# A change to a kernel

A Trainium2 kernel in raw Bass. Each change is traced through the code before it is run; then its result is given, and at the end why.

## The inputs

From the reference program:

~~~python
kernel_name = 'mk_xattn_ffn_d1_seqx_r4_2ba1f2'
~~~

The reference program's inputs, by name, type and shape:

~~~text
x: float32 [8, 512, 256]
ctx_1024: float32 [8, 64, 256]
L0_ffn_w1: float32 [1024, 256]
L0_ffn_b1: float32 [1024]
L0_ffn_w2: float32 [256, 1024]
L0_ffn_b2: float32 [256]
~~~

## The kernel

This version passes the check below. Parts that the changes do not touch are left out, as marked.

~~~python
import math
import concourse.bass as bass
from concourse import mybir
from contextlib import ExitStack
BIG = 1e30
B, T, D = 8, 512, 256
I = 64
HID = 1024
P = 128
W = 64
CH = T // W
HR = I // 2
SLOTS = HR + CH
TW = 32
NC = T // TW
NQ = P // TW
NU = 2 * NC
EW = 2 * TW + 1
KH = D // P
EPS = 1e-5
LOADS = 4
CL = NC // LOADS
UL = 2 * CL
NG = NU // 4
QUADS = T // P
# ... lines 26 to 32 stand in the diff
WARM = (10, 7, 2)
QMAX, QMIN = 127.0, -128.0
def align_ffn_kernel(nc: bass.Bass, x, ctx_in, w1, b1, w2, b2, out):
# ... lines 36 to 39 left out
    x_v = x.rearrange("(q h) (c w) d -> q h w c d", h=2, w=TW)
    ctx_v = ctx_in.rearrange("(q h) i d -> (h i) q d", h=2)
    with ExitStack() as ctx:
        def sb(name, shape, dt=f32):
            return ctx.enter_context(nc.sbuf_tensor(name, shape, dt))
        def bank(name, shape, dt=f32):
            return ctx.enter_context(nc.psum_tensor(name, shape, dt))
        def sem(name):
            return ctx.enter_context(nc.semaphore(name))
        X = sb("X", [P, NU, D])
# ... lines 50 to 55 left out
        centred_sum = sb("centred_sum", [P, NU])
        std = sb("std", [P, NU])
        var_eps = sb("var_eps", [P, NU])
        rstd = sb("rstd", [P, NU])
        bb_part = sb("bb_part", [P, NU])
        bb = sb("bb", [P, NU])
        lengths = sb("lengths", [P, 2, UL, I])
        S = sb("S", [P, NQ, D])
        S_hi = sb("S_hi", [P, NQ, D], bf16)
        S_mid = sb("S_mid", [P, NQ, D], bf16)
        S_lo = sb("S_lo", [P, NQ, D], bf16)
        Sc = sb("Sc", [P, NQ, D])
        S_r1 = Sc
# ... lines 69 to 74 stand in the diff
        norms = sb("norms", [P, 2, UL, I])
        mirrored = sb("mirrored", [P, 2, UL, HR])
        E = sb("E", [P, SLOTS, EW])
        Dm = sb("Dm", [P, SLOTS, W + 1])
        M = sb("M", [P, SLOTS, W + 1])
        R = sb("R", [P, SLOTS + 1, W + 1])
        carry = sb("carry", [P, SLOTS + 1])
        init0 = sb("init0", [P, 1])
        NL = sb("NL", [P, SLOTS, W + 1], bf16)
        A = sb("A", [P, SLOTS, W], bf16)
        code = sb("code", [P, SLOTS, W], bf16)
        Y = sb("Y", [P, SLOTS, W + 1], bf16)
        enter = sb("enter", [P, 2, W + 1], bf16)
        bcarry = sb("bcarry", [P, SLOTS + 1], bf16)
        first_of = sb("first_of", [P, P // CH])
        upper_of = sb("upper_of", [P, CH + 1, NQ, 2])
        lower_of = sb("lower_of", [P, CH + 1, NQ, 2])
        half_of = sb("half_of", [P, NQ, 2 * CH])
        batch_of_u = sb("batch_of_u", [P, NQ, 2, CH])
        column_batch = sb("column_batch", [P, 2, 2, CH])
        first = sb("first", [P, 1])
# ... lines 96 to 112 stand in the diff
        meet_min = sb("meet_min", [P, W])
        meet_over = sb("meet_over", [P, W])
        meet_cost = sb("meet_cost", [P, W])
        meet_at = sb("meet_at", [P, W])
        best = sb("best", [P, 1])
        best_at = sb("best_at", [P, 1])
        bests = sb("bests", [P, 2, 2 * 2 * CH])
        bests_T = sb("bests_T", [P, 2, 2 * 2 * CH])
# ... lines 121 to 127 stand in the diff
        w1_raw = sb("w1_raw", [P, NH, D])
        w2_raw = sb("w2_raw", [P, OT, HID])
        w_int = sb("w_int", [P, 2, NH * D], i16)
        w1_q = w1_raw[:, :, :].rearrange("p n d -> p (n d)").bitcast(bf16)[:, 0:NH * D].rearrange(
            "p (n d) -> p n d", d=D)
        w2_q = w2_raw[:, :, :].rearrange("p n d -> p (n d)").bitcast(bf16)[:, 0:OT * HID].rearrange(
# ... lines 134 to 137 left out
        b1_int = sb("b1_int", [P, NH], i16)
        b1_q = sb("b1_q", [P, NH])
        b1_s = sb("b1_s", [P, NH])
        b2_raw = sb("b2_raw", [1, D])
        b2_int = sb("b2_int", [1, D], i16)
        b2_q = sb("b2_q", [1, D])
        b2_rows = sb("b2_rows", [P, D], bf16)
# ... lines 145 to 168 left out
        turn_banks = [bank01[0], bank01[1], flat4.bitcast(f32), bank5]
        x_in = [sem(f"x_in{k}") for k in range(LOADS)]
# ... lines 171 to 176 stand in the diff
        path_in = [sem(f"path_in{k}") for k in range(QUADS)]
        out_stored = [[sem(f"out_stored{a}{h}") for h in range(2)] for a in range(2)]
        ident_made = sem("ident_made")
        table_ready = sem("table_ready")
        pool_const = sem("pool_const")
        moments_made = sem("moments_made")
        spread_order = sem("spread_order")
# ... lines 184 to 187 left out
        ctx_split = sem("ctx_split")
        ctx_rest = sem("ctx_rest")
        w_clip = sem("w_clip")
        b_clip = sem("b_clip")
        dve_order = sem("dve_order")
        var_ready = sem("var_ready")
        ctx_centred = sem("ctx_centred")
        ctx_len_ready = sem("ctx_len_ready")
        step_done = sem("step_done")
        back_done = sem("back_done")
        cells_done = sem("cells_done")
# ... lines 199 to 208 left out
        w_rounded = sem("w_rounded")
        wT_copied = sem("wT_copied")
# ... lines 211 to 222 left out
        def tile_of(k, j):
            return NC * (j // CL) + CL * k + j % CL
# ... lines 225 to 229 left out
        path_dram = [nc.dram_tensor(f"path_dram{e}", (P, SLOTS, W), bf16) for e in range(2)]
# ... lines 231 to 234 left out
        def load_path(queue, k, h, e, cc):
            c = CQ * QUAD_ORDER[k] + cc
            row, slot = (CH * h + c, c) if e == 0 else (2 * CH + CH * h + CH - 1 - c, c + 1)
            src = bass.AP(path_dram[e], (row * SLOTS + slot) * W, [[W, HR], [TW * SLOTS * W, NQ], [1, W]])
# ... lines 239 to 254 stand in the diff
            sp.dma_start(b2_raw[:, :], b2.rearrange("(o d) -> o d", o=1)).then_inc(w_loaded, 16)
            sp.dma_start(b1_raw[:, :], b1.rearrange("(p n) -> p n", n=NH)).then_inc(w_loaded, 16)
            sp.wait_ge(moments_made, NU)
            for g in range(NG):
# ... lines 259 to 270 stand in the diff
            for k in range(QUADS):
                if k == 2:
                    sp.wait_ge(path_out[INNER + 1], 32)
# ... lines 274 to 281 left out
            for a in range(2):
                for h in range(2):
                    sp.wait_ge(out_stored[a][h], 16 * 2 * (NG // 2))
        @block.gpsimd
        def _(pool):
            nc.gpsimd.memset(ident[:, :], 0.0).then_inc(ident_made, 1)
# ... lines 288 to 293 stand in the diff
            pool.wait_ge(masks_made, 6)
            nc.gpsimd.affine_select(out=first_of[:, :], in_=first_of[:, :], compare_op=ALU.not_equal, fill=1.0, base=0,
                                    pattern=[[-CH, P // CH]], channel_multiplier=1).then_inc(masks_made, 1)
            nc.gpsimd.affine_select(out=upper_of[:, 0:CH, :, :], in_=upper_of[:, 0:CH, :, :], compare_op=ALU.not_equal,
# ... lines 298 to 302 left out
            nc.gpsimd.affine_select(out=half_of[:, :, :], in_=half_of[:, :, :], compare_op=ALU.not_equal, fill=1.0,
                                    base=-2 * CH, pattern=[[-TW, NQ], [-1, 2 * CH]],
                                    channel_multiplier=1).then_inc(masks_made, 1)
            nc.gpsimd.affine_select(out=batch_of_u[:, :, :, :], in_=batch_of_u[:, :, :, :], compare_op=ALU.not_equal,
                                    fill=1.0, base=-CH, pattern=[[-TW, NQ], [-2 * CH, 2], [-1, CH]],
                                    channel_multiplier=1).then_inc(masks_made, 1)
# ... lines 309 to 316 stand in the diff
                                    base=0, pattern=[[-1, P]], channel_multiplier=1).then_inc(pool_const, 1)
            nc.gpsimd.memset(Dm[:, 0, 0:1], 0.0).then_inc(pool_const, 1)
            nc.gpsimd.memset(Dm[:, 1:SLOTS, 0:1], 0.0).then_inc(pool_const, 1)
            nc.gpsimd.memset(M[:, :, 0:1], BIG).then_inc(pool_const, 1)
            nc.gpsimd.memset(R[:, 0, :], BIG).then_inc(pool_const, 1)
            nc.gpsimd.memset(R[:, 1, 0:1], BIG).then_inc(pool_const, 1)
            nc.gpsimd.memset(NL[:, :, 0:1], 0.0).then_inc(pool_const, 1)
# ... lines 324 to 330 stand in the diff
                us = slice(UL * k, UL * k + UL)
                pool.wait_ge(moments_made, UL * (k + 1))
                nc.gpsimd.tensor_tensor(mean_gap[:, us], stats[:, us, 1], stats[:, us, 4],
# ... lines 334 to 358 stand in the diff
                    pool.wait_ge(prods_made, 4 * (k - 1))
                nc.gpsimd.tensor_tensor(
                    lengths[:, k % 2, :, :].rearrange("p (h c) i -> p h c i", h=2),
# ... lines 362 to 385 stand in the diff
                halves = (norms[:, k % 2, :, 0:HR], mirrored[:, k % 2, :, :])
                for e in range(2):
                    act.wait_ge(prods_made, 4 * k + 3 + e)
                    nc.scalar.activation(halves[e], halves[e], ACT.Relu).then_inc(clamped, 1)
                act.wait_ge(pool_const, 3)
                for e in range(2):
                    act.wait_ge(clamped, 2 * k + e + 1)
                    n0 = CL * k if e == 0 else NC - CL - CL * k
                    dst = bass.AP(E, 2 * CH * e + n0 * (TW + 1), [[SLOTS * EW, P], [CH, 2], [TW + 1, CL], [EW, HR]])
                    nc.scalar.activation(dst, halves[e].rearrange("p (h c) i -> p h c i", h=2), ACT.Sqrt).then_inc(rooted, 1)
# ... lines 396 to 401 stand in the diff
                n = k * (UL // 2) + j
                act.wait_ge(xT_done, n + 1)
                if k >= 2 and j == 0:
# ... lines 405 to 410 stand in the diff
                for e in range(2):
                    rows = src[:, :, 0:HR] if e == 0 else src[:, :, I - 1:HR - 1:-1]
                    nc.scalar.activation(ST[:, 2 * b:2 * b + 2, :, :, HR * e:HR * e + HR].rearrange("p q k h i -> p (q k h) i"),
                                         rows, ACT.Copy).then_inc(ctxT_copied, 1)
            act.wait_ge(aa_done, 1)
# ... lines 416 to 438 stand in the diff
            nc.scalar.activation(w_int[:, 1, :], w2_raw[:, :, :].rearrange("p n d -> p (n d)"), ACT.Copy,
# ... lines 440 to 447 stand in the diff
                if n < NH // 2:
                    dst = w1T[:, :, 2 * n * P:2 * n * P + 2 * P].rearrange("p k (m n) -> p m k n", m=2)
                    src = src.rearrange("p (m k n) -> p m k n", m=2, k=KH)
# ... lines 451 to 457 stand in the diff
            def copy_xqT(g, k):
                if k == 0:
# ... lines 460 to 462 left out
                nc.scalar.activation(xqT[:, g % 2, k, :], bank4[:, k, :], ACT.Copy).then_inc(xqT_copied, 1)
            def round_hidden(g, n):
                act.wait_ge(h_done, NH * g + n + 1)
                if g >= 2 and n == 0:
# ... lines 467 to 475 stand in the diff
            for k in range(2):
                for e in range(2):
# ... lines 478 to 484 stand in the diff
                round_hidden(0, n)
# ... lines 486 to 498 left out
        def _(v):
            own = [0]
            def link(ins):
                own[0] += 1
                ins.then_inc(dve_order, 1)
                v.wait_ge(dve_order, own[0])
            v.wait_ge(ctx_loaded, 16)
            for q in range(NQ):
                nc.vector.bn_stats(ctx_stats[:, q, :], S[:, q, :]).then_inc(dve_order, 1)
            own[0] += NQ
            v.wait_ge(dve_order, own[0])
            for q in range(NQ):
# ... lines 511 to 556 stand in the diff
                    v.wait_ge(rooted, 2 * (k - 1))
                flat = dist_banks[k][:, :, :].rearrange("p a b -> p (a b)").rearrange("p (u i) -> p u i", i=I)
                part = norms[:, k % 2, :, :]
                nc.vector.tensor_tensor(part, flat, rstd[:, UL * k:UL * k + UL].unsqueeze(2).to_broadcast([P, UL, I]),
                                        ALU.mult).then_inc(prods_made, 1)
                v.wait_ge(prods_made, 4 * k + 1)
                v.wait_ge(lengths_made, k + 1)
                for rows in (slice(HR, I), slice(0, HR)):
                    nc.vector.tensor_tensor(part[:, :, rows], part[:, :, rows], lengths[:, k % 2, :, rows],
                                            ALU.add).then_inc(prods_made, 1)
                v.wait_ge(prods_made, 4 * k + 2)
                nc.vector.stream_shuffle(mirrored[:, k % 2, :, :].rearrange("p (h c) i -> p h c i", h=2),
                                         part[:, :, HR:I].rearrange("p (h c) i -> p h c i", h=2)[:, :, ::-1, :],
                                         mirror).then_inc(prods_made, 1)
# ... lines 571 to 574 left out
            def scales(k):
                us = slice(UL * k, UL * k + UL)
                v.wait_ge(std_ready, k + 1)
                nc.vector.reciprocal(rstd[:, us], std[:, us]).then_inc(rstd_ready, 1)
                v.wait_ge(rstd_ready, k + 1)
# ... lines 580 to 589 left out
            def diagonal(s):
                return nc.vector.tensor_tensor(A[:, s, :], R[:, s, W - 1::-1], M[:, s, W:0:-1], ALU.is_le)
            steps = [0]
            scan_at = []
# ... lines 594 to 608 stand in the diff
                        signal(nc.vector.tensor_tensor_scan(R[:, 1, 1:W + 1], M[:, 0, 1:W + 1], Dm[:, 0, 1:W + 1],
                                                            init0[:, :], ALU.min, ALU.add))
                    else:
                        signal(nc.vector.tensor_tensor_scan(R[:, s + 1, :], M[:, s, :], Dm[:, s, :],
# ... lines 613 to 616 left out
            def load_moments(k):
                for j in range(UL):
                    moments(k, j)
# ... lines 620 to 634 stand in the diff
            forward(0, 1)
            to_chunks(SLOTS // 4, SLOTS)
# ... lines 637 to 674 stand in the diff
            def on_path(lo, hi):
                nc.vector.tensor_scalar(A[:, lo:hi, W - 1::-1], Y[:, lo:hi, 0:W], 1.0, None, ALU.is_equal).then_inc(cells_done, 1)
                for_lower = Y[:, hi - 1:lo - 1:-1, 0:W] if lo else Y[:, hi - 1::-1, 0:W]
                nc.vector.tensor_scalar(flags_rev[:, SLOTS - hi:SLOTS - lo, :], for_lower, 1.0, None,
                                        ALU.is_equal).then_inc(cells_done, 1)
# ... lines 680 to 717 left out
            def finish(g, t0, t1):
# ... lines 719 to 723 left out
                nc.vector.scalar_tensor_tensor(
                    out=res[:, g % 2, t0:t1, :].rearrange("p j d -> p (j d)"),
                    in0=bank67[h][:, t0 % 2:t0 % 2 + t1 - t0, :].rearrange("p j d -> p (j d)"),
# ... lines 727 to 747 stand in the diff
                                                 bcarry[:, s + 1:s + 2], ALU.is_le, ALU.add).then_inc(back_done, 1)
                else:
                    nc.vector.tensor_tensor_scan(Y[:, s, :], NL[:, s, :], enter[:, s % 2, :], bcarry[:, s + 1:s + 2],
                                                 ALU.is_lt, ALU.add).then_inc(back_done, 1)
                n += 1
                scan_n = n
# ... lines 754 to 761 stand in the diff
            clip_hidden(0, 0)
# ... lines 763 to 781 left out
        def _(pe):
            pe.wait_ge(ident_made, 2)
            def ctx_T():
                pe.wait_ge(ctx_centred, NQ)
                for b in range(2):
                    flat = bank67[b][:, :, :].rearrange("p j d -> p (j d)")
                    for m in range(4):
                        q, k = 2 * b + m // KH, m % KH
                        mm = nc.tensor.transpose(flat[:, m * P:m * P + P], Sc[:, q, k * P:k * P + P], ident[:, :])
                    mm.then_inc(ctxT_done, 1)
                pe.wait_ge(ctx_len_ready, 1)
                for q in range(NQ):
                    mm = nc.tensor.matmul(bank5[TW * q:TW * q + TW, 0:P], ctx_lens[:, q, :], ident[:, :],
                                          start=True, stop=True)
                mm.then_inc(aa_done, 1)
            def dots(k):
                flat = dist_banks[k][:, :, :].rearrange("p a b -> p (a b)")
                for j in range(UL):
# ... lines 800 to 802 left out
                    for kk in range(KH):
                        for q in range(NQ):
                            mm = nc.tensor.matmul(flat[TW * q:TW * q + TW, j * I:j * I + I],
# ... lines 806 to 815 stand in the diff
                        pe.wait_ge(aa_copied, 2)
# ... lines 817 to 867 left out
            def output(g, part):
# ... lines 869 to 878 left out
                if n0:
# ... lines 880 to 886 stand in the diff
                    nc.tensor.matmul(bank67[0][:, :, :].rearrange("p j d -> p (j d)"), w1T[:, 0, 0:P], w1T[:, 0, 0:512],
# ... lines 888 to 928 left out
~~~

## The check

Each version is built for the chip and then run in the instruction-level simulator with its race detector on. The run must end, and the outputs must be finite and agree with the reference within bounds. A version can fail by a data race, a semaphore race, a deadlock, NaN or inf, wrong values, a read of memory that it has not written, or a refusal by the build. The simulator fills memory that was never written with NaN and refuses most reads of bytes that still belong to an earlier tile. The race detector takes semaphore waits and drains, with what follows from them, as order. Queue order serves between TensorE's matmuls and transposes, except in the row-tile case below; on another engine it does not order a compute instruction's write after an earlier compute instruction's read, whatever the distance. It also counts as data races, when nothing orders them, two engines on one PSUM bank and 32-partition quadrant, reads included; two matmuls from different row tiles of one tiling mode into one bank and quadrant; and two Pool instructions in which different Q7 cores both read or both write the same 16 partitions, the cores being counted from each operand's start partition. A wait on an engine's compute instruction covers its earlier compute instructions. Most reads of SBUF or PSUM bytes last written under another tensor's name are refused, padding included.

## Change 1, to the kernel above

~~~diff
--- before.py
+++ after.py
@@ -26,7 +26,10 @@
 CQ = CH // QUADS
 QUAD_ORDER = (1, 2, 0, 3)
 PIECE_AT = (30, 20, 10, 2, 0)
+ACT_LOADS = 2
+TURNS_FIRST = 3
 INNER = PIECE_AT.index(2)
+SHIFTS = (128.0, 255.0, 127.0, 31.75, 2032.0, -1.0, 1.0)
 NH = HID // P
 OT = D // P
 ACT_ONE, W_ONE = 16.0, 64.0
@@ -69,6 +72,7 @@
         ctx_stats = sb("ctx_stats", [P, NQ, 6])
         ctx_mv = sb("ctx_mv", [P, NQ, 2])
         ctx_len = sb("ctx_len", [P, NQ])
+        ctx_shift = sb("ctx_shift", [P, NQ])
         ctx_lens = sb("ctx_lens", [P, NQ, TW])
         ST = sb("ST", [P, NQ, KH, 2, I])
         aa = sb("aa", [P, 2, I])
@@ -96,17 +100,17 @@
         upper = sb("upper", [P, CH + 1])
         lower = sb("lower", [P, CH + 1])
         is_lower = sb("is_lower", [P, 1])
+        lower_big = sb("lower_big", [P, 1])
+        own_slot = sb("own_slot", [P, CH + 1])
         odd_batch = sb("odd_batch", [P, 1])
         last_row = sb("last_row", [P, CH])
         other = sb("other", [P, 2 * 2 * CH])
         order_raw = sb("order_raw", [P, 3, W], mybir.dt.int32)
         order_low = sb("order_low", [P, 3, W], mybir.dt.int32)
         order = sb("order", [P, 3, W])
-        start_order = sb("start_order", [P, CH + 1, W + 1])
-        start_low = code[:, :, :].rearrange("p s w -> p (s w)").bitcast(f32)[:, 0:(CH + 1) * (W + 1)].rearrange(
-            "p (k w) -> p k w", w=W + 1)
-        meet_rows = lengths[:, :, :, :].rearrange("p a u i -> p (a u i)")[:, 0:CH * (W + 1)].rearrange(
-            "p (k w) -> p k w", w=W + 1)
+        order_back = sb("order_back", [P, W + 1])
+        order_gap = sb("order_gap", [P, W])
+        start_slots = sb("start_slots", [P, CH + 1])
         flags_rev = XT[:, :, :, :, :].rearrange("p a u k d -> p (a u k d)").bitcast(bf16)[:, 0:SLOTS * W].rearrange(
             "p (s w) -> p s w", w=W)
         meet = sb("meet", [P, W + 1])
@@ -121,7 +125,9 @@
         least = sb("least", [P, 1])
         chosen = sb("chosen", [P, 2 * 2 * CH])
         start = sb("start", [P, 1])
+        NL_more = sb("NL_more", [P, CH + 1, W + 1], bf16)
         NL_start = sb("NL_start", [P, CH + 1, W + 1], bf16)
+        shifts = sb("shifts", [P, len(SHIFTS)])
         ident = sb("ident", [P, P])
         table_in = sb("table_in", [P, 1])
         ident_bf = sb("ident_bf", [P, P], bf16)
@@ -171,6 +177,13 @@
         ctx_loaded = sem("ctx_loaded")
         w_loaded = sem("w_loaded")
         masks_made = sem("masks_made")
+        shifts_made = sem("shifts_made")
+        length_order = sem("length_order")
+        cells_early = sem("cells_early")
+        cells_squared = sem("cells_squared")
+        w_shift = sem("w_shift")
+        b_shift = sem("b_shift")
+        ctx_mean = sem("ctx_mean")
         lengths_made = sem("lengths_made")
         x_again = [sem(f"x_again{g}") for g in range(NG)]
         path_out = [sem(f"path_out{p}") for p in range(len(PIECE_AT))]
@@ -239,16 +252,21 @@
             at = I * h + HR * e
             dst = PB[at:at + HR, 2 * k:2 * k + 2, :, :].rearrange("i g t w -> i (g t) w")[:, h:8:2, W * cc:W * cc + W]
             queue.dma_start(dst, src).then_inc(path_in[k], 16)
+        def back_count(lo):
+            return 2 + 4 * (SLOTS - lo) + max(0, SLOTS - max(lo, HR))
+        def load_x(queue, k, h):
+            u0 = tile_of(k, CL * h)
+            for q in range(NQ):
+                queue.dma_start(X[TW * q:TW * q + TW, u0:u0 + CL, :],
+                                x_v[q, h, :, CL * k:CL * k + CL, :]).then_inc(x_in[k], 16)
         block = ctx.enter_context(nc.Block())
         @block.sync
         def _(sp):
             sp.dma_start(S[:, :, :], ctx_v).then_inc(ctx_loaded, 16)
             for k in range(LOADS):
-                for h in range(2):
-                    u0 = tile_of(k, CL * h)
-                    for q in range(NQ):
-                        sp.dma_start(X[TW * q:TW * q + TW, u0:u0 + CL, :],
-                                     x_v[q, h, :, CL * k:CL * k + CL, :]).then_inc(x_in[k], 16)
+                load_x(sp, k, 0)
+                if k >= ACT_LOADS:
+                    load_x(sp, k, 1)
             sp.wait_ge(xT_done, LOADS * UL // 2)
             sp.dma_start(w1_raw[:, :, :], w1.rearrange("(p n) d -> p n d", n=NH)).then_inc(w_loaded, 16)
             sp.dma_start(w2_raw[:, :, :], w2.rearrange("(n p) d -> p n d", p=P)).then_inc(w_loaded, 16)
@@ -259,12 +277,12 @@
                 b, c = batch_of(g, 0), quad_of(g)
                 sp.dma_start(X[:, 4 * g:4 * g + 4, :], tiles_in[:, b:b + 4, c, :]).then_inc(x_again[g], 16)
             for p in range(INNER):
-                sp.wait_ge(cells_done, 2 * p + 2)
+                sp.wait_ge(cells_early, 2 * p + 2)
                 for e in range(2):
                     store_path(sp, p, e)
-            sp.wait_ge(cells_done, 2 * INNER + 1)
+            sp.wait_ge(cells_done, 1)
             store_path(sp, INNER, 0)
-            sp.wait_ge(cells_done, 2 * INNER + 3)
+            sp.wait_ge(cells_done, 3)
             store_path(sp, INNER + 1, 0)
             for p in range(INNER + 1):
                 sp.wait_ge(path_out[p], 32)
@@ -288,6 +306,11 @@
             pool.wait_ge(ident_made, 1)
             nc.gpsimd.affine_select(out=ident[:, :], in_=ident[:, :], compare_op=ALU.not_equal, fill=1.0, base=0,
                                     pattern=[[-1, P]], channel_multiplier=1).then_inc(ident_made, 1)
+            nc.gpsimd.memset(E[:, :, :], 0.0).then_inc(pool_const, 1)
+            nc.gpsimd.memset(ident_bf[:, :], 0.0).then_inc(pool_const, 1)
+            for i, shift in enumerate(SHIFTS):
+                nc.gpsimd.memset(shifts[:, i:i + 1], shift).then_inc(shifts_made, 1)
+            pool.wait_ge(ctx_mean, 1)
             for i, (t, n) in enumerate(((first_of, P // CH), (upper_of, (CH + 1) * NQ * 2), (lower_of, (CH + 1) * NQ * 2),
                                         (half_of, NQ * 2 * CH), (batch_of_u, NQ * 2 * CH), (column_batch, 4 * CH))):
                 nc.gpsimd.memset(bass.AP(t, 0, [[n, P], [1, n]]), 0.0).then_inc(masks_made, 1)
@@ -309,8 +332,6 @@
             nc.gpsimd.memset(column_batch[:, :, 1, :], 1.0).then_inc(masks_made, 1)
             for i, (base, step, chan) in enumerate(((2 ** 13 - 1, -1, -W), (2 ** 13 - W, 1, -W), (W - 1, -1, W))):
                 nc.gpsimd.iota(order_raw[:, i, :], pattern=[[step, W]], base=base, channel_multiplier=chan).then_inc(masks_made, 1)
-            nc.gpsimd.memset(E[:, :, :], 0.0).then_inc(pool_const, 1)
-            nc.gpsimd.memset(ident_bf[:, :], 0.0).then_inc(pool_const, 1)
             pool.wait_ge(pool_const, 2)
             nc.gpsimd.memset(bass.AP(E, HR * EW, [[SLOTS * EW, P], [CH, 4], [TW + 1, NC]]), BIG).then_inc(pool_const, 1)
             nc.gpsimd.affine_select(out=ident_bf[:, :], in_=ident_bf[:, :], compare_op=ALU.not_equal, fill=1.0,
@@ -324,7 +345,7 @@
             nc.gpsimd.memset(NL[:, SLOTS - 1, 1:W + 1], 1.0).then_inc(pool_const, 1)
             nc.gpsimd.memset(enter[:, :, :], 0.0).then_inc(pool_const, 1)
             nc.gpsimd.memset(bcarry[:, :], 0.0).then_inc(pool_const, 1)
-            nc.gpsimd.memset(start_order[:, :, :], 0.0).then_inc(pool_const, 1)
+            nc.gpsimd.memset(order_back[:, W:W + 1], -1.0).then_inc(pool_const, 1)
             nc.gpsimd.memset(b2_rows[:, :], 0.0).then_inc(pool_const, 1)
             nc.gpsimd.memset(ones[:, :], 1.0).then_inc(pool_const, 1)
             def spread_of(k):
@@ -334,25 +355,25 @@
                                         ALU.subtract).then_inc(spread_order, 1)
                 nc.gpsimd.tensor_tensor(half_sums[:, us], stats[:, us, 2], stats[:, us, 5],
                                         ALU.add).then_inc(spread_order, 1)
-                pool.wait_ge(spread_order, 7 * k + 1)
+                pool.wait_ge(spread_order, 5 * k + 1)
                 nc.gpsimd.tensor_scalar(gap_scaled[:, us], mean_gap[:, us], math.sqrt(D) / 2, 0.0, ALU.mult,
                                         ALU.add).then_inc(spread_order, 1)
-                pool.wait_ge(spread_order, 7 * k + 3)
+                pool.wait_ge(spread_order, 5 * k + 3)
                 nc.gpsimd.tensor_tensor(gap_square[:, us], gap_scaled[:, us], gap_scaled[:, us],
                                         ALU.mult).then_inc(spread_order, 1)
-                pool.wait_ge(spread_order, 7 * k + 4)
+                pool.wait_ge(spread_order, 5 * k + 4)
                 nc.gpsimd.tensor_tensor(centred_sum[:, us], gap_square[:, us], half_sums[:, us],
                                         ALU.add).then_inc(spread_order, 1)
-                pool.wait_ge(spread_order, 7 * k + 5)
+                pool.wait_ge(spread_order, 5 * k + 5)
                 nc.gpsimd.tensor_scalar(var_eps[:, us], centred_sum[:, us], 1.0 / D, EPS, ALU.mult,
                                         ALU.add).then_inc(var_ready, 1)
             def token_lengths(k):
                 us = slice(UL * k, UL * k + UL)
                 pool.wait_ge(rstd_ready, k + 1)
-                nc.gpsimd.tensor_tensor(bb_part[:, us], centred_sum[:, us], rstd[:, us], ALU.mult).then_inc(spread_order, 1)
-                pool.wait_ge(spread_order, 7 * k + 6)
-                nc.gpsimd.tensor_tensor(bb[:, us], bb_part[:, us], rstd[:, us], ALU.mult).then_inc(spread_order, 1)
-                pool.wait_ge(spread_order, 7 * k + 7)
+                nc.gpsimd.tensor_tensor(bb_part[:, us], centred_sum[:, us], rstd[:, us], ALU.mult).then_inc(length_order, 1)
+                pool.wait_ge(length_order, 2 * k + 1)
+                nc.gpsimd.tensor_tensor(bb[:, us], bb_part[:, us], rstd[:, us], ALU.mult).then_inc(length_order, 1)
+                pool.wait_ge(length_order, 2 * k + 2)
                 if k == 0:
                     pool.wait_ge(aa_copied, 2)
                 if k >= 2:
@@ -362,24 +383,14 @@
                     aa[:, :, :].unsqueeze(2).to_broadcast([P, 2, CL, I]),
                     bb[:, us].rearrange("p (h c) -> p h c", h=2).unsqueeze(3).to_broadcast([P, 2, CL, I]),
                     ALU.add).then_inc(lengths_made, 1)
-            for k in range(LOADS):
-                spread_of(k)
-                token_lengths(k)
+            spread_of(0)
             pool.wait_ge(ctx_split, 1)
             pool.wait_ge(ctxT_done, 2)
             nc.gpsimd.tensor_tensor(S_r1[:, :, :], S[:, :, :], S_hi[:, :, :], ALU.subtract).then_inc(ctx_rest, 1)
-            pool.wait_ge(w_rounded, 4)
-            nc.gpsimd.tensor_scalar(b1_q[:, :], b1_int[:, :], QMAX, QMIN, ALU.min, ALU.max).then_inc(b_clip, 1)
-            nc.gpsimd.tensor_scalar(b2_q[:, :], b2_int[:, :], QMAX, QMIN, ALU.min, ALU.max).then_inc(b_clip, 1)
-            pool.wait_ge(b_clip, 2)
-            nc.gpsimd.tensor_scalar(b1_s[:, :], b1_q[:, :], ACT_ONE / W_ONE, 0.0, ALU.mult, ALU.add).then_inc(b_clip, 1)
-            pool.wait_ge(pool_const, 15)
-            nc.gpsimd.tensor_scalar(b2_rows[0:1, :], b2_q[:, :], ACT_ONE, 0.0, ALU.mult, ALU.add).then_inc(b_clip, 1)
-            for half, dst in enumerate((w1_q, w2_q)):
-                nc.gpsimd.tensor_scalar(dst.rearrange("p a b -> p (a b)"), w_int[:, half, :], QMAX, QMIN, ALU.min,
-                                        ALU.max).then_inc(w_clip, 1)
-            pool.wait_ge(ctx_split, 2)
-            nc.gpsimd.tensor_tensor(S_lo[:, :, :], S_r1[:, :, :], S_mid[:, :, :], ALU.subtract).then_inc(ctx_rest, 1)
+            for k in range(1, LOADS):
+                spread_of(k)
+                token_lengths(k - 1)
+            token_lengths(LOADS - 1)
         @block.scalar
         def _(act):
             def roots(k):
@@ -396,6 +407,8 @@
             def spread(k):
                 act.wait_ge(var_ready, k + 1)
                 nc.scalar.activation(std[:, UL * k:UL * k + UL], var_eps[:, UL * k:UL * k + UL], ACT.Sqrt).then_inc(std_ready, 1)
+            for k in range(ACT_LOADS):
+                load_x(act, k, 1)
             act.wait_ge(ident_made, 2)
             nc.scalar.activation(table_in[:, :], ident[:, 0:1], ACT.Sqrt).then_inc(table_ready, 1)
             def copy_xT(k, j):
@@ -405,6 +418,12 @@
                     act.wait_ge(dot_done, k - 1)
                 nc.scalar.activation(XT[:, k % 2, 2 * j:2 * j + 2, :, :].rearrange("p u k n -> p (u k n)"),
                                      turn_banks[n % 4][:, :], ACT.Copy).then_inc(xT_copied, 1)
+            act.wait_ge(ctx_mean, 1)
+            for q in range(NQ):
+                nc.scalar.activation(Sc[:, q, :], S[:, q, :], ACT.Identity, bias=ctx_shift[:, q:q + 1],
+                                     scale=-2.0).then_inc(ctx_centred, 1)
+            for j in range(TURNS_FIRST):
+                copy_xT(0, j)
             for b in range(2):
                 act.wait_ge(ctxT_done, b + 1)
                 src = bank67[b][:, :, :].rearrange("p j d -> p (j d)").rearrange("p (m i) -> p m i", i=I)
@@ -416,23 +435,24 @@
             src = bank5[:, 0:P].rearrange("p (h i) -> p h i", h=2)
             nc.scalar.activation(aa[:, :, 0:HR], src[:, :, 0:HR], ACT.Copy).then_inc(aa_copied, 1)
             nc.scalar.activation(aa[:, :, HR:I], src[:, :, I - 1:HR - 1:-1], ACT.Copy).then_inc(aa_copied, 1)
-            for j in range(UL // 2):
+            for j in range(TURNS_FIRST, UL // 2):
                 copy_xT(0, j)
+            nc.scalar.activation(S_hi[:, :, :], S[:, :, :], ACT.Copy).then_inc(ctx_split, 1)
             spread(0)
             for j in range(UL // 2):
                 copy_xT(1, j)
-            roots(0)
             spread(1)
             for j in range(UL // 2):
                 copy_xT(2, j)
-            roots(1)
+            act.wait_ge(ctx_rest, 1)
+            nc.scalar.activation(S_mid[:, :, :], S_r1[:, :, :], ACT.Copy).then_inc(ctx_split, 1)
+            roots(0)
             spread(2)
             for j in range(UL // 2):
                 copy_xT(3, j)
-            roots(2)
             spread(3)
-            roots(3)
-            nc.scalar.activation(S_hi[:, :, :], S[:, :, :], ACT.Copy).then_inc(ctx_split, 1)
+            for k in range(1, LOADS):
+                roots(k)
             act.wait_ge(w_loaded, 64)
             nc.scalar.activation(w_int[:, 0, :], w1_raw[:, :, :].rearrange("p n d -> p (n d)"), ACT.Copy,
                                  scale=W_ONE).then_inc(w_rounded, 1)
@@ -440,8 +460,25 @@
                                  scale=W_ONE).then_inc(w_rounded, 1)
             nc.scalar.activation(b1_int[:, :], b1_raw[:, :], ACT.Copy, scale=W_ONE).then_inc(w_rounded, 1)
             nc.scalar.activation(b2_int[:, :], b2_raw[:, :], ACT.Copy, scale=W_ONE).then_inc(w_rounded, 1)
-            act.wait_ge(ctx_rest, 1)
-            nc.scalar.activation(S_mid[:, :, :], S_r1[:, :, :], ACT.Copy).then_inc(ctx_split, 1)
+            w_parts = [t.rearrange("p a b -> p (a b)") for t in (w1_q, w2_q)]
+            act.wait_ge(shifts_made, len(SHIFTS))
+            act.wait_ge(w_rounded, 4)
+            for half, part in enumerate(w_parts):
+                nc.scalar.activation(part, w_int[:, half, :], ACT.Relu, bias=shifts[:, 0:1]).then_inc(w_shift, 1)
+            nc.scalar.activation(b1_q[:, :], b1_int[:, :], ACT.Relu, bias=shifts[:, 0:1]).then_inc(b_shift, 1)
+            nc.scalar.activation(b2_q[:, :], b2_int[:, :], ACT.Relu, bias=shifts[0:1, 0:1]).then_inc(b_shift, 1)
+            for half, part in enumerate(w_parts):
+                act.wait_ge(w_shift, half + 1)
+                nc.scalar.activation(part, part, ACT.Relu, bias=shifts[:, 1:2], scale=-1.0).then_inc(w_clip, 1)
+            act.wait_ge(b_shift, 2)
+            nc.scalar.activation(b1_q[:, :], b1_q[:, :], ACT.Relu, bias=shifts[:, 1:2], scale=-1.0).then_inc(b_shift, 1)
+            nc.scalar.activation(b2_q[:, :], b2_q[:, :], ACT.Relu, bias=shifts[0:1, 1:2], scale=-1.0).then_inc(b_shift, 1)
+            act.wait_ge(b_shift, 4)
+            act.wait_ge(pool_const, 15)
+            nc.scalar.activation(b1_s[:, :], b1_q[:, :], ACT.Identity, bias=shifts[:, 3:4],
+                                 scale=-ACT_ONE / W_ONE).then_inc(b_clip, 1)
+            nc.scalar.activation(b2_rows[0:1, :], b2_q[:, :], ACT.Identity, bias=shifts[0:1, 4:5],
+                                 scale=-ACT_ONE).then_inc(b_clip, 1)
             for n in range(NH):
                 act.wait_ge(wT_done, n + 1)
                 src = (flat4, turn5)[n % 2][:, 0:512]
@@ -451,7 +488,7 @@
                 else:
                     m = n - NH // 2
                     dst = w2T[:, 2 * m:2 * m + 2, :].rearrange("p m n -> p (m n)")
-                nc.scalar.activation(dst, src, ACT.Copy).then_inc(wT_copied, 1)
+                nc.scalar.activation(dst, src, ACT.Identity, bias=shifts[:, 2:3], scale=-1.0).then_inc(wT_copied, 1)
             def deviation(g):
                 act.wait_ge(var2_ready, g + 1)
                 nc.scalar.activation(std2[:, 4 * g:4 * g + 4], var_scaled[:, 4 * g:4 * g + 4], ACT.Sqrt).then_inc(std2_ready, 1)
@@ -467,9 +504,18 @@
                     act.wait_ge(hq_ready, (NH // 2) * (g - 1))
                 nc.scalar.activation(h_int[:, g % 2, n, :], bank01[n % 2][:, :], ACT.Identity, bias=b1_s[:, n:n + 1],
                                      scale=1.0 / W_ONE).then_inc(h_rounded, 1)
-            act.wait_ge(cells_done, 2 * INNER + 2)
+            for p in range(INNER):
+                lo, hi = PIECE_AT[p], PIECE_AT[p - 1] if p else SLOTS
+                act.wait_ge(back_done, back_count(lo))
+                nc.scalar.activation(code[:, lo:hi, :], Y[:, lo:hi, 0:W], ACT.Square, bias=shifts[:, 5:6]).then_inc(cells_squared, 1)
+                act.wait_ge(cells_squared, p + 1)
+                nc.scalar.activation(A[:, lo:hi, W - 1::-1], code[:, lo:hi, :], ACT.Identity, bias=shifts[:, 6:7],
+                                     scale=-1.0).then_inc(cells_early, 1)
+                nc.scalar.activation(flags_rev[:, SLOTS - hi:SLOTS - lo, :], code[:, hi - 1:lo - 1:-1, :], ACT.Identity,
+                                     bias=shifts[:, 6:7], scale=-1.0).then_inc(cells_early, 1)
+            act.wait_ge(cells_done, 2)
             store_path(act, INNER, 1)
-            act.wait_ge(cells_done, 2 * INNER + 4)
+            act.wait_ge(cells_done, 4)
             store_path(act, INNER + 1, 1)
             for p in range(INNER + 1):
                 act.wait_ge(path_out[p], 32)
@@ -478,7 +524,7 @@
                     for cc in range(CQ):
                         load_path(act, k, 1, e, cc)
             deviation(0)
-            act.wait_ge(b_clip, 4)
+            act.wait_ge(b_clip, 2)
             for m in range(2):
                 copy_xqT(0, m)
             for n in range(NH):
@@ -511,46 +557,42 @@
                 nc.vector.bn_aggr(ctx_mv[:, q, :], ctx_stats[:, q, :]).then_inc(dve_order, 1)
             own[0] += NQ
             v.wait_ge(dve_order, own[0])
-            for q in range(NQ):
-                nc.vector.tensor_scalar(Sc[:, q, :], S[:, q, :], ctx_mv[:, q, 0:1], -2.0,
-                                        ALU.subtract, ALU.mult).then_inc(ctx_centred, 1)
+            nc.vector.tensor_scalar(ctx_shift[:, :], ctx_mv[:, :, 0], 2.0, None, ALU.mult).then_inc(ctx_mean, 1)
             link(nc.vector.tensor_tensor(ctx_len[:, :], ctx_mv[:, :, 0], ctx_mv[:, :, 0], ALU.mult))
             link(nc.vector.tensor_tensor(ctx_len[:, :], ctx_len[:, :], ctx_mv[:, :, 1], ALU.add))
             nc.vector.tensor_scalar(ctx_lens[:, :, :], ctx_len[:, :].unsqueeze(2).to_broadcast([P, NQ, TW]), float(D),
                                     None, ALU.mult).then_inc(ctx_len_ready, 1)
-            v.wait_ge(masks_made, 15)
-            for dst, src in ((first[:, :], first_of[:, :]), (upper[:, :], upper_of[:, :, :, :].rearrange("p k q h -> p k (q h)")),
-                             (lower[:, :], lower_of[:, :, :, :].rearrange("p k q h -> p k (q h)")),
-                             (is_lower[:, :], half_of[:, :, :].rearrange("p q m -> p (q m)")),
-                             (odd_batch[:, :], batch_of_u[:, :, :, :].rearrange("p q e c -> p (q e c)"))):
-                nc.vector.reduce_max(dst, src, mybir.AxisListType.X).then_inc(dve_order, 1)
-            nc.vector.tensor_scalar(order_low[:, :, :], order_raw[:, :, :], T - 1, None, ALU.bitwise_and).then_inc(dve_order, 1)
-            v.wait_ge(pool_const, 14)
-            own[0] += 6
-            v.wait_ge(dve_order, own[0])
-            link(nc.vector.tensor_scalar(order[:, :, :], order_low[:, :, :], 1.0, None, ALU.add))
-            nc.vector.tensor_scalar(init0[:, :], first[:, :], -BIG, BIG, ALU.mult, ALU.add).then_inc(dve_order, 1)
-            nc.vector.tensor_scalar(Dm[:, 1:SLOTS, 0], Dm[:, 1:SLOTS, 0], 1.0, first[:, :], ALU.mult,
-                                    ALU.add).then_inc(dve_order, 1)
-            nc.vector.tensor_tensor(last_row[:, :], upper[:, 0:CH], lower[:, 1:CH + 1], ALU.add).then_inc(dve_order, 1)
-            nc.vector.tensor_scalar(other[:, :], column_batch[:, :, :, :].rearrange("p e h c -> p (e h c)"), odd_batch[:, :],
-                                    None, ALU.subtract).then_inc(dve_order, 1)
-            nc.vector.tensor_scalar(is_lower[:, :], is_lower[:, :], BIG, None, ALU.mult).then_inc(dve_order, 1)
-            wide = [P, CH + 1, W]
-            nc.vector.tensor_tensor(start_order[:, :, 0:W], upper[:, :].unsqueeze(2).to_broadcast(wide),
-                                    order[:, 1:2, :].to_broadcast(wide), ALU.mult).then_inc(dve_order, 1)
-            nc.vector.tensor_tensor(start_low[:, :, 0:W], lower[:, :].unsqueeze(2).to_broadcast(wide),
-                                    order[:, 2:3, :].to_broadcast(wide), ALU.mult).then_inc(dve_order, 1)
-            own[0] += 7
-            v.wait_ge(dve_order, own[0])
-            nc.vector.tensor_scalar(Dm[:, 1:SLOTS, 0], Dm[:, 1:SLOTS, 0], BIG, None, ALU.mult).then_inc(dve_order, 1)
-            nc.vector.scalar_tensor_tensor(out=other[:, :], in0=other[:, :], scalar=BIG, in1=other[:, :], op0=ALU.mult,
-                                           op1=ALU.mult).then_inc(dve_order, 1)
-            nc.vector.tensor_tensor(start_order[:, :, 0:W], start_order[:, :, 0:W], start_low[:, :, 0:W],
-                                    ALU.add).then_inc(dve_order, 1)
-            own[0] += 3
-            v.wait_ge(dve_order, own[0])
-            link(nc.vector.tensor_scalar(other[:, :], other[:, :], is_lower[:, :], None, ALU.add))
+            def masks():
+                v.wait_ge(masks_made, 15)
+                for dst, src in ((first[:, :], first_of[:, :]), (upper[:, :], upper_of[:, :, :, :].rearrange("p k q h -> p k (q h)")),
+                                 (lower[:, :], lower_of[:, :, :, :].rearrange("p k q h -> p k (q h)")),
+                                 (is_lower[:, :], half_of[:, :, :].rearrange("p q m -> p (q m)")),
+                                 (odd_batch[:, :], batch_of_u[:, :, :, :].rearrange("p q e c -> p (q e c)"))):
+                    nc.vector.reduce_max(dst, src, mybir.AxisListType.X).then_inc(dve_order, 1)
+                nc.vector.tensor_scalar(order_low[:, :, :], order_raw[:, :, :], T - 1, None, ALU.bitwise_and).then_inc(dve_order, 1)
+                v.wait_ge(pool_const, 14)
+                own[0] += 6
+                v.wait_ge(dve_order, own[0])
+                link(nc.vector.tensor_scalar(order[:, :, :], order_low[:, :, :], 1.0, None, ALU.add))
+                nc.vector.tensor_scalar(init0[:, :], first[:, :], -BIG, BIG, ALU.mult, ALU.add).then_inc(dve_order, 1)
+                nc.vector.tensor_scalar(Dm[:, 1:SLOTS, 0], Dm[:, 1:SLOTS, 0], 1.0, first[:, :], ALU.mult,
+                                        ALU.add).then_inc(dve_order, 1)
+                nc.vector.tensor_tensor(last_row[:, :], upper[:, 0:CH], lower[:, 1:CH + 1], ALU.add).then_inc(dve_order, 1)
+                nc.vector.tensor_scalar(other[:, :], column_batch[:, :, :, :].rearrange("p e h c -> p (e h c)"), odd_batch[:, :],
+                                        None, ALU.subtract).then_inc(dve_order, 1)
+                nc.vector.tensor_scalar(lower_big[:, :], is_lower[:, :], BIG, None, ALU.mult).then_inc(dve_order, 1)
+                nc.vector.tensor_tensor(own_slot[:, :], upper[:, :], lower[:, :], ALU.add).then_inc(dve_order, 1)
+                nc.vector.tensor_tensor(order_gap[:, :], order[:, 2, :], order[:, 1, :], ALU.subtract).then_inc(dve_order, 1)
+                own[0] += 7
+                v.wait_ge(dve_order, own[0])
+                nc.vector.scalar_tensor_tensor(out=order_back[:, 0:W], in0=order_gap[:, :], scalar=is_lower[:, :], in1=order[:, 1, :],
+                                               op0=ALU.mult, op1=ALU.add).then_inc(dve_order, 1)
+                nc.vector.tensor_scalar(Dm[:, 1:SLOTS, 0], Dm[:, 1:SLOTS, 0], BIG, None, ALU.mult).then_inc(dve_order, 1)
+                nc.vector.scalar_tensor_tensor(out=other[:, :], in0=other[:, :], scalar=BIG, in1=other[:, :], op0=ALU.mult,
+                                               op1=ALU.mult).then_inc(dve_order, 1)
+                own[0] += 3
+                v.wait_ge(dve_order, own[0])
+                link(nc.vector.tensor_scalar(other[:, :], other[:, :], lower_big[:, :], None, ALU.add))
             def distances(k):
                 v.wait_ge(dot_done, k + 1)
                 if k >= 2:
@@ -594,15 +636,22 @@
             def signal(ins):
                 steps[0] += 1
                 ins.then_inc(step_done, 1)
+            def meeting_row(c):
+                if c == 0:
+                    return nc.vector.tensor_scalar(meet[:, :], R[:, HR, :], last_row[:, 0:1], None, ALU.mult)
+                return nc.vector.scalar_tensor_tensor(out=meet[:, :], in0=R[:, HR + c, :], scalar=last_row[:, c:c + 1],
+                                                      in1=meet[:, :], op0=ALU.mult, op1=ALU.add)
             def forward(lo, hi):
                 for s in range(lo, hi):
                     if s:
                         v.wait_ge(step_done, scan_at[s - 1])
-                    signal(nc.vector.tensor_tensor(M[:, s, 1:W + 1], R[:, s, 1:W + 1], R[:, s, 0:W], ALU.min))
                     if s:
                         signal(nc.vector.stream_shuffle(carry[:, s:s + 1], R[:, s, W:W + 1], right))
+                    signal(nc.vector.tensor_tensor(M[:, s, 1:W + 1], R[:, s, 1:W + 1], R[:, s, 0:W], ALU.min))
                     ready = steps[0]
-                    if s >= 2:
+                    if s >= HR:
+                        signal(meeting_row(s - HR))
+                    elif s >= 2:
                         signal(diagonal(s - 2))
                     v.wait_ge(step_done, ready)
                     if s == 0:
@@ -620,15 +669,16 @@
             load_moments(0)
             load_moments(1)
             scales(0)
-            distances(0)
             load_moments(2)
             scales(1)
-            distances(1)
+            distances(0)
             load_moments(3)
             scales(2)
+            distances(1)
+            scales(3)
             distances(2)
-            scales(3)
             distances(3)
+            masks()
             v.wait_ge(rooted, 2 * LOADS)
             to_chunks(0, SLOTS // 4)
             v.wait_ge(skewed, 2)
@@ -637,38 +687,49 @@
             forward(1, SLOTS // 4)
             v.wait_ge(skewed, 4)
             forward(SLOTS // 4, SLOTS - 1)
-            v.wait_ge(step_done, steps[0])
-            rows = [P, CH, W + 1]
-            link(nc.vector.tensor_tensor(meet_rows[:, :, :], R[:, HR:HR + CH, :],
-                                         last_row[:, :].unsqueeze(2).to_broadcast(rows), ALU.mult))
+            columns = column_batch[:, :, :, :].rearrange("p e h c -> p (e h c)")
+            v.wait_ge(step_done, scan_at[SLOTS - 2])
+            link(meeting_row(CH - 1))
             signal(nc.vector.tensor_tensor(M[:, SLOTS - 1, 1:W + 1], R[:, SLOTS - 1, 1:W + 1], R[:, SLOTS - 1, 0:W], ALU.min))
-            link(nc.vector.reduce_sum(meet[:, :], meet_rows[:, :, :].rearrange("p c w -> p w c"), mybir.AxisListType.X))
+            link(nc.vector.tensor_tensor(meet_min[:, :], meet[:, 1:W + 1], meet[:, 0:W], ALU.min))
             signal(not_left(SLOTS - 3))
-            signal(diagonal(SLOTS - 3))
-            link(nc.vector.tensor_tensor(meet_min[:, :], meet[:, 1:W + 1], meet[:, 0:W], ALU.min))
+            link(nc.vector.stream_shuffle(meet_over[:, :], meet_min[:, :], across))
             signal(not_left(SLOTS - 2))
-            signal(diagonal(SLOTS - 2))
-            link(nc.vector.stream_shuffle(meet_over[:, :], meet_min[:, :], across))
-            v.wait_ge(step_done, steps[0])
-            signal(diagonal(SLOTS - 1))
             link(nc.vector.tensor_tensor(meet_cost[:, :], meet[:, 1:W + 1], meet_over[:, W - 1::-1], ALU.add))
-            signal(nc.vector.tensor_scalar(NL_start[:, :, :], NL[:, HR - 1:SLOTS, :], 1.0, None, ALU.add))
+            signal(diagonal(HR - 2))
             link(nc.vector.tensor_reduce(best[:, :], meet_cost[:, :], mybir.AxisListType.X, ALU.min))
+            nc.vector.scalar_tensor_tensor(out=meet_at[:, :], in0=meet_cost[:, :], scalar=best[:, :], in1=order[:, 0, :],
+                                           op0=ALU.is_equal, op1=ALU.mult).then_inc(dve_order, 1)
             nc.vector.tensor_scalar(bests[:, 0, :], other[:, :], best[:, :], None, ALU.add).then_inc(dve_order, 1)
+            own[0] += 2
+            signal(diagonal(HR - 1))
+            v.wait_ge(dve_order, own[0] - 1)
+            nc.vector.reduce_max(best_at[:, :], meet_at[:, :], mybir.AxisListType.X).then_inc(dve_order, 1)
             own[0] += 1
-            link(nc.vector.scalar_tensor_tensor(out=meet_at[:, :], in0=meet_cost[:, :], scalar=best[:, :], in1=order[:, 0, :],
-                                                op0=ALU.is_equal, op1=ALU.mult))
-            link(nc.vector.reduce_max(best_at[:, :], meet_at[:, :], mybir.AxisListType.X))
-            link(nc.vector.tensor_scalar(bests[:, 1, :], column_batch[:, :, :, :].rearrange("p e h c -> p (e h c)"), 0.0,
-                                         best_at[:, :], ALU.mult, ALU.add))
+            signal(diagonal(HR + 0))
+            v.wait_ge(dve_order, own[0])
+            nc.vector.tensor_scalar(bests[:, 1, :], columns, 0.0, best_at[:, :], ALU.mult, ALU.add).then_inc(dve_order, 1)
+            own[0] += 1
+            signal(diagonal(HR + 1))
+            v.wait_ge(step_done, steps[0] - 4)
+            signal(nc.vector.tensor_scalar(NL_more[:, :, :], NL[:, HR - 1:SLOTS, :], 1.0, None, ALU.add))
+            v.wait_ge(dve_order, own[0])
             link(nc.vector.transpose(bests_T[:, :, :], bests[:, :, :]))
+            signal(diagonal(HR + 2))
             link(nc.vector.tensor_reduce(least[:, :], bests_T[:, 0, :], mybir.AxisListType.X, ALU.min))
+            signal(diagonal(HR + 3))
             link(nc.vector.scalar_tensor_tensor(out=chosen[:, :], in0=bests_T[:, 0, :], scalar=least[:, :],
                                                 in1=bests_T[:, 1, :], op0=ALU.is_equal, op1=ALU.mult))
+            signal(diagonal(HR + 4))
             link(nc.vector.reduce_max(start[:, :], chosen[:, :], mybir.AxisListType.X))
+            signal(diagonal(HR + 5))
+            link(nc.vector.tensor_scalar(start_slots[:, :], own_slot[:, :], start[:, :], None, ALU.mult))
+            signal(diagonal(SLOTS - 1))
+            signal(diagonal(HR + 6))
+            def start_at(k):
+                return nc.vector.scalar_tensor_tensor(out=NL_start[:, k, :], in0=order_back[:, :], scalar=start_slots[:, k:k + 1],
+                                                      in1=NL_more[:, k, :], op0=ALU.not_equal, op1=ALU.mult)
             v.wait_ge(step_done, steps[0])
-            link(nc.vector.scalar_tensor_tensor(out=NL_start[:, :, :], in0=start_order[:, :, :], scalar=start[:, :],
-                                                in1=NL_start[:, :, :], op0=ALU.not_equal, op1=ALU.mult))
             def steps_of(s):
                 return nc.vector.scalar_tensor_tensor(out=code[:, s, :], in0=A[:, s, :], scalar=1.0,
                                                       in1=NL[:, s, 1:W + 1], op0=ALU.add, op1=ALU.mult)
@@ -727,21 +788,21 @@
                     scalar=1.0 / (ACT_ONE * W_ONE),
                     in1=X[:, u0:u0 + t1 - t0, :].rearrange("p j d -> p (j d)"),
                     op0=ALU.mult, op1=ALU.add).then_inc(res_ready, t1 - t0)
+            start_at(CH).then_inc(back_done, 1)
             steps_of(SLOTS - 1).then_inc(back_done, 1)
-            n = 1
+            n = 2
             scan_n = 0
             for s in range(SLOTS - 1, -1, -1):
                 if s < SLOTS - 1:
                     v.wait_ge(back_done, scan_n)
+                    nc.vector.stream_shuffle(bcarry[:, s + 1:s + 2], Y[:, s + 1, W:W + 1], left).then_inc(back_done, 1)
                     nc.vector.scalar_tensor_tensor(out=enter[:, s % 2, 0:W], in0=Y[:, s + 1, 0:W], scalar=1.0,
                                                    in1=code[:, s + 1, :], op0=ALU.is_equal,
                                                    op1=ALU.mult).then_inc(back_done, 1)
-                    nc.vector.stream_shuffle(bcarry[:, s + 1:s + 2], Y[:, s + 1, W:W + 1], left).then_inc(back_done, 1)
                     n += 2
-                    lo = s + 1
-                    if lo in PIECE_AT:
-                        p = PIECE_AT.index(lo)
-                        on_path(lo, PIECE_AT[p - 1] if p else SLOTS)
+                    if s + 1 in PIECE_AT[INNER:]:
+                        p = PIECE_AT.index(s + 1)
+                        on_path(s + 1, PIECE_AT[p - 1])
                 v.wait_ge(back_done, n)
                 if s >= HR - 1:
                     nc.vector.tensor_tensor_scan(Y[:, s, :], NL_start[:, s - HR + 1, :], enter[:, s % 2, :],
@@ -754,8 +815,13 @@
                 if s:
                     steps_of(s - 1).then_inc(back_done, 1)
                     n += 1
+                if s >= HR:
+                    start_at(s - HR).then_inc(back_done, 1)
+                    n += 1
             v.wait_ge(back_done, n)
             on_path(0, PIECE_AT[-2])
+            v.wait_ge(ctx_split, 2)
+            nc.vector.tensor_tensor(S_lo[:, :, :], S_r1[:, :, :], S_mid[:, :, :], ALU.subtract).then_inc(ctx_rest, 1)
             add_aligned(0)
             quantise(0)
             add_aligned(1)
@@ -806,10 +872,11 @@
                                                   XT[:, k % 2, j, kk, TW * q:TW * q + TW],
                                                   ST[:, q, kk, h, :], start=(kk == 0), stop=(kk == KH - 1))
                 mm.then_inc(dot_done, 1)
-            ctx_T()
             for k in range(LOADS):
                 for j in range(UL // 2):
                     n = k * (UL // 2) + j
+                    if n == TURNS_FIRST:
+                        ctx_T()
                     if j == 0:
                         pe.wait_ge(x_in[k], 16 * 2 * NQ)
                     if n == 3:
@@ -880,7 +947,7 @@
                     mm.then_inc(y_done, 1)
             pe.wait_ge(ctx_rest, 2)
             pe.wait_ge(pool_const, 16)
-            pe.wait_ge(b_clip, 4)
+            pe.wait_ge(b_clip, 2)
             pe.wait_ge(wT_copied, NH)
             def keep_warm(count):
                 for i in range(count):
~~~

### Trace

1. Hunks, in order.
- Constants: `ACT_LOADS`, `TURNS_FIRST`, `SHIFTS` (seven values).
- SBUF: `ctx_shift`, `lower_big`, `own_slot`, `order_back`, `order_gap`, `start_slots`, `NL_more`, `shifts` are added; `start_order`, `start_low` (in `code`) and `meet_rows` (in `lengths`) go.
- Seven new semaphores; `back_count`, `load_x`.
- SP: half of X loads 0 and 1 move to ACT; the first stores wait on `cells_early`.
- Pool: E and ident_bf memsets move up, `shifts` memsets, a wait on `ctx_mean`; spread/length counts split; weight clipping and S_lo leave.
- ACT: centring, S_hi/S_mid earlier, roots reordered, clipping by Relu pairs, early path cells.
- DVE: `masks()` deferred, distances reordered, meeting row accumulated, diagonals spread out, start applied per slot, S_lo.
- PE: `ctx_T` at n==3, `b_clip` waits 2.

2. Sizes: T=512, NC=16, CL=4, UL=8, HR=32, CH=8, SLOTS=40, NQ=4, INNER=3. Added bytes per partition: NL_more 1170, order_back 260, order_gap 256 and some small ones; start_order gave back 2340. The footprint shrinks.

3. Can `x_in[k]`, now raised from two queues, be met early? Each k still gets 2*NQ DMAs of 16, 128 in all, and PE waits `16 * 2 * NQ`. The Trainium skill's DMA page says only the full count means landed, and this is the full count. The wait inside `moments` is left out. The two halves write disjoint tiles.

4. Pool's counts. pool_const runs: E 1, ident_bf 2, BIG 3, affine_select 4, Dm 5 and 6, M 7, R 8 and 9, NL 10 and 11, enter 12, bcarry 13, order_back 14, b2_rows 15, ones 16. The waits on 2, 3, 14, 15 and 16 keep their meaning. Pool's `ctx_mean` wait needs only DVE's context statistics.

5. spread_order is raised five times per k: mean_gap 5k+1, half_sums 5k+2, gap_scaled 5k+3, gap_square 5k+4, centred_sum 5k+5. The waits match the operand each time. length_order is 2k+1 and 2k+2, also matched. Every increment of each comes from Pool in order.

6. Is centring on ACT right and ordered? -2*S + 2*mean equals the old (S-mean)*-2. `act.wait_ge(ctx_mean, 1)` covers ctx_shift, and S through DVE's earlier wait. PE waits ctx_centred 4. Pool overwrites Sc only after `ctxT_done` 2, when both transposed banks have been read from Sc.

7. PE and ACT at the start: PE makes turns 0, 1, 2 and then ctx_T; ACT centres, copies turns 0..2, copies bank67 and bank5, then turn 3. Turn 3 uses bank5, behind `pe.wait_ge(aa_copied, 2)`. No cycle.

8. Is there a cycle in the distance phase? scales(1) needs ACT spread(1), which needs Pool spread_of(1). Pool before that needs S_hi (ctx_split 1), issued by ACT ahead of spread(0). scales(2) needs ACT spread(2) after copy_xT(2), `ctx_rest` 1 and roots(0); roots(0) needs prods_made 4, from distances(0), earlier on DVE. scales(3) needs copy_xT(3,0), dot_done 2, and no later distance. distances(2) needs rooted 2 and lengths_made 3; token_lengths(2) asks prods_made 4. distances(3) needs rooted 4: roots(1) after prods_made 8. It all advances.

9. masks(): six increments, a link, seven, three, a link; the additions match. order_back = is_lower*(order2-order1)+order1, with is_lower kept unscaled because BIG now goes to lower_big. order is 1..512, so the fp32 arithmetic is exact. Pool wrote column W as -1 before pool_const 14.

10. Does `start_at` equal the old test? Where own_slot is 0, start_slots is 0 and order_back is never 0, so the factor is 1, as before. Where own_slot is 1, it compares order_back with start. Equality needs upper and lower to be exclusive within a partition; last_row already adds them as alternatives. Part of the mask construction is left out.

11. Forward: at s=32 meeting_row(0), at s=38 meeting_row(6). Each reads meet after the wait on scan_at[s-1], issued behind the previous meeting row. Row 7 reads R[39] after scan_at[38]. Diagonals: 0..29 in forward, then 30, 31, 32..37, 39, 38: all forty. The wait `steps[0] - 4` leaves only diagonals 30..33 outside, so not_left(38) is covered before NL_more, and M[39] before diagonal 39.

12. The reduced `link` chain: meet_at and bests row 0 add two; `own[0] - 1` covers meet_at before reduce_max; `own[0]` covers best_at before bests row 1; one more wait precedes the transpose. Each scalar operand is thus waited for.

13. Does back_count free `code` in time? Counts: start_at(8) 1, steps_of(39) 2, scan 39 at 3, steps 4, start_at(7) 5, shuffle 6, enter 7, scan 38 at 8. Scan 32 is 38, scan 31 is 43, scan 30 is 47, steps_of(29) 48, shuffle 49, enter 50. back_count(30)=2+40+8=50, exactly the enter that reads code[30]. For 20 it is 90 (scan 87, enter 90); for 10, 130. The swapped shuffle makes enter the last one. ACT may then overwrite code[lo:hi] and A[lo:hi]; steps_of has read A there. The cells_squared wait guards the two Identity passes.

14. Is 1-(Y-1)^2 the same as Y==1? It is for Y in {0,1,2}. Each scan adds a 0/1 comparison and an enter of 0, 1 or 2. A 3 needs a carried state and an entering diagonal at one cell; one path per chunk has a zero state before its entry, and NL=1 after an exit clears state 1. So 3 is not met.

15. Remaining pieces: `s + 1` = 2 gives on_path(2,10), cells_done 1 and 2; on_path(0,2) gives 3 and 4. SP waits 1 and 3, ACT 2 and 4; each names its array. flags_rev is a view of XT, under the same name.

16. Weights: Relu(w+128), then Relu(255-that), is 127-clip(w); integers to 255 are exact in bf16, and larger ones clip to 0. `127 - src` after the transpose restores w. w_rounded 4 guards the overlay on w1_raw and w2_raw. b1_s: 31.75-0.25*(127-b)=b/4; b2: 2032-16*(127-b)=16b. `shifts_made` 7 precedes all these bias reads. w_shift 1 and 2, b_shift 2 and 4 and pool_const 15 order the rest of the clipping; both b_clip waits became 2.

17. S_lo on DVE waits ctx_split 2, itself behind ctx_rest 1, so ctx_rest reaches 2 in one order. DVE reaches it without the output matmuls, so PE's wait on 2 closes no cycle among the printed lines.

18. Weighing: no fault stands. The riskiest new access is ACT's Square into code[lo:hi], closed by `act.wait_ge(back_done, back_count(lo))`. Left-out waits and last-bit changes in the centred context leave some doubt. The forecast is a pass.

Verdict before the run: it passes the check (chance of passing: 87 in 100).

### Result

The version passed the check. It also gave the right result on a Trainium2 chip.

## Why change 1 passed

A near version failed with a data race:

~~~text
RaceCondition: Single-core race (core 0)
READ(bests) without proper synchronization with prior op WRITE(bests) which is DVE instruction #291, but this READ is only synchronized with DVE instructions through #289.
Prior Instruction I-1114 : DVE TensorScalarPtr wait:S[dve_order]>=36 out=[dt.float32@bests_set+32:[[64, 128], [1, 32]]] in=[dt.float32@column_batch_set:[[32, 128], [1, 32]], 0, dt.float32@best_at_set:[[1, 128], [1, 1]]] op0=AluOpType.mult reverse0=False op1=AluOpType.add reverse1=False apply_transpose=False is_tensor_scalar_addr=False is_scalar_tensor_tensor=False is_tensor_tensor_scan=False negate_second_output=False  update:S[dve_order]++1
[cut]
~~~

From that version to this one:

~~~diff
--- before.py
+++ after.py
@@ -346,5 +346,5 @@
             nc.gpsimd.memset(enter[:, :, :], 0.0).then_inc(pool_const, 1)
             nc.gpsimd.memset(bcarry[:, :], 0.0).then_inc(pool_const, 1)
-            nc.gpsimd.memset(order_back[:, W:W + 1], 0.0).then_inc(pool_const, 1)
+            nc.gpsimd.memset(order_back[:, W:W + 1], -1.0).then_inc(pool_const, 1)
             nc.gpsimd.memset(b2_rows[:, :], 0.0).then_inc(pool_const, 1)
             nc.gpsimd.memset(ones[:, :], 1.0).then_inc(pool_const, 1)
@@ -714,4 +714,5 @@
             v.wait_ge(step_done, steps[0] - 4)
             signal(nc.vector.tensor_scalar(NL_more[:, :, :], NL[:, HR - 1:SLOTS, :], 1.0, None, ALU.add))
+            v.wait_ge(dve_order, own[0])
             link(nc.vector.transpose(bests_T[:, :, :], bests[:, :, :]))
             signal(diagonal(HR + 2))
~~~

The easiest place to break is the loosened DVE chain. The old code wrapped the `bests[:, 1, :]` write in `link`, which waits after issue. The new one only increments `dve_order`, then issues `diagonal(HR + 1)` and `NL_more` before the transpose reads `bests`. The closing line is `v.wait_ge(dve_order, own[0])` in front of `nc.vector.transpose`.

The near version lacks that line. Its message names the write to `bests` at +32, with `wait:S[dve_order]>=36`, as DVE instruction #291, while the read is ordered only through #289. The count agrees: `own[0]` is 28 after `masks()`, 33 after `best`, 35 after `meet_at` and `bests[:, 0, :]`, 36 after `best_at`; the row 1 write makes it 37. `v.wait_ge(step_done, steps[0] - 4)` reaches only `not_left(SLOTS - 2)`, so it cannot cover that write. The rule, that waits and drains make order, comes from the check as stated; the VectorE page likewise says DRAIN does not make a same-engine read after write safe. That page's stale reads vanished with one intervening op, and two stand here, so harm on a chip is unclear (not run).

The other differing line sets `order_back` column W to -1.0. With 0.0, slots whose `start_slots` is 0 would compare equal there and zero `NL_start`: likely wrong values, not run separately.

The trace in hindsight. Step 12 decided it: it counted the thinned chain and noted that "one more wait precedes the transpose", the very line the near version lacks. Recounted, its waits stand at 34 for `meet_at`, 36 for `best_at` and 37 for the row 1 write. Steps 9 and 10 also close the other differing line, through -1 in column W and "order_back is never 0". Step 18 ranked the Square into `code` as riskiest; its `back_count` values 50, 90 and 130 recount correctly. Steps 3 and 10 left open the wait inside `moments` and part of the mask construction; step 14 argued from path structure that no 3 arises. The simulator pass and the correct chip result settle these for the tested inputs.

To carry over. When a chain of issue-and-wait links on VectorE is thinned so other work fits between, count the semaphore for each later reader and check that a wait reaches its last writer, intervening instructions notwithstanding.
